# A change to a kernel

A Trainium2 kernel in Tile. Each change is traced through the code before it is run; then its result is given, and at the end why.

## The inputs

From the reference program:

~~~python
kernel_name = 'mk_sandwich_d1_jaxref_r4_050e3d'
_drawn_inputs = setup_inputs
def setup_inputs(seed: int=0):
    np.random.seed(seed)
    _w = jnp.asarray
    def _L0_attn_setup():
        import jax, jax.numpy as jnp
        import numpy as np
        H = 1024
        D = H // 4
        key = jax.random.key(seed)
        k1, k2, k3, k4, k5 = jax.random.split(key, 5)
        x = jax.random.normal(k1, (4, 1024, H), dtype=jnp.float32)
        s_in = 1.0 / np.sqrt(H)
        Wqkv = jax.random.normal(k2, (H, 3 * D), dtype=jnp.float32) * s_in
        bqkv = jax.random.normal(k3, (3 * D,), dtype=jnp.float32) * 0.01
        Wo = jax.random.normal(k4, (D, H), dtype=jnp.float32) * (1.0 / np.sqrt(D))
        bo = jax.random.normal(k5, (H,), dtype=jnp.float32) * 0.01
        return {'x': x, 'Wqkv': Wqkv, 'bqkv': bqkv, 'Wo': Wo, 'bo': bo}
    _L0_attn_in = _L0_attn_setup()
    def _L0_ffn_setup():
        import jax, jax.numpy as jnp
        import numpy as np
        D = 1024
        F = 2752
        B, S = (4, 512)
        key = jax.random.key(seed)
        k_x, k_g, k_u, k_d = jax.random.split(key, 4)
        scale = 0.02
        return {'x': jax.random.normal(k_x, (B, S, D), dtype=jnp.float32), 'W_gate': jax.random.normal(k_g, (F, D), dtype=jnp.float32) * scale, 'W_up': jax.random.normal(k_u, (F, D), dtype=jnp.float32) * scale, 'W_down': jax.random.normal(k_d, (D, F), dtype=jnp.float32) * scale}
    _L0_ffn_in = _L0_ffn_setup()
    _d = {'L0_attn_x': _L0_attn_in['x'], 'L0_attn_Wqkv': _L0_attn_in['Wqkv'], 'L0_attn_bqkv': _L0_attn_in['bqkv'], 'L0_attn_Wo': _L0_attn_in['Wo'], 'L0_attn_bo': _L0_attn_in['bo'], 'L0_ffn_W_gate': _L0_ffn_in['W_gate'], 'L0_ffn_W_up': _L0_ffn_in['W_up'], 'L0_ffn_W_down': _L0_ffn_in['W_down']}
    _x0 = _d['L0_attn_x']
    _d['L0_attn_x'] = jax.random.normal(jax.random.fold_in(jax.random.key(seed), 1), (1, 2048, 1024), dtype=_x0.dtype)
    del _x0
    return _d
def setup_inputs(seed=0):
    import zlib
    import numpy as np
    out = dict(_drawn_inputs(seed))
    spreads = {}
    factors = {}
    for name, (base, spread) in spreads.items():
        noise = np.random.default_rng([zlib.crc32(name.encode()), seed]).standard_normal(out[name].shape)
        drawn = base * np.exp(spread * noise) if base else spread * noise
        out[name] = jnp.asarray(drawn.astype(out[name].dtype))
    for name, factor in factors.items():
        out[name] = (out[name] * factor).astype(out[name].dtype)
    return out
~~~

## The kernel

This version passes the check below. Parts that the changes do not touch are left out, as marked.

~~~python
from contextlib import ExitStack, nullcontext
import concourse.bass as bass
import concourse.tile as tile
from concourse import mybir
from concourse.masks import make_identity
from concourse._compat import with_exitstack
F32 = mybir.dt.float32
F32R = mybir.dt.float32r
AF = mybir.ActivationFunctionType
ALU = mybir.AluOpType
AX = mybir.AxisListType
PSUM = bass.MemoryType.PSUM
P = 128
T = 2048
C = 1024
D = 256
F = 2752
NT = T // P
NC_ = C // P
G = 512
NG = T // G
TB = G // P
FB = F // P
FR = F - FB * P
NKB = T // P
EPS = 1e-5
NPAIR = 10
HS = ("A11", "A12", "A22", "S1", "S2", "S3", "S4")
@with_exitstack
def block_kernel(ctx, tc, x, xt, wqk, wqk_t, wv, bqk, bv, wo, bo, wgu, wlast, wd, out):
    nc = tc.nc
    def pool(name, side=None, **kw):
        return tc.alloc_tile_pool(name=name, bufs=1, side=side, reuse_waits="tile", **kw)
    def tl(p, shape, dt, name):
        return p.tile(shape, dt, tag=name, name=name, bufs=1)
    cpool = pool("const")
    ident = tl(cpool, [P, P], F32, "ident")
    make_identity(nc, ident)
    bqk_s = tl(cpool, [P, 4], F32, "bqk_s")
    bv_s = tl(cpool, [P, D], F32, "bv_s")
    bo_s = tl(cpool, [P, C], F32, "bo_s")
    mhalf = tl(cpool, [P, 16], F32, "mhalf")[:, 0:1]
    nc.vector.memset(mhalf, -0.5)
    ys = [tl(cpool, [P, 32], F32, f"ys{i}") for i in range(2 * TB)]
    NSM = 8
    small = [tl(cpool, [P, 32], F32, f"small{i}") for i in range(NSM)]
    small_n = [0]
    def small_tile():
        small_n[0] += 1
        return small[small_n[0] % NSM]
    bank_pool = pool("banks", space=PSUM)
    bank = [tl(bank_pool, [P, 512], F32, f"bank{i}") for i in range(8)]
    dram = ctx.enter_context(tc.tile_pool(name="dram", bufs=1, space=bass.MemoryType.DRAM))
    q_d = [tl(dram, [P, 2, G], F32, f"q_d{g}") for g in range(NG)]
    mr_d = [tl(dram, [P, 2 * TB], F32, f"mr_d{g}") for g in range(NG)]
    xT_d = [tl(dram, [C, G], F32, f"xT_d{g}") for g in range(NG)]
    at_d = [tl(dram, [P, C], F32, f"at_d{t}") for t in range(NT)]
    x1_d = [tl(dram, [P, C], F32, f"x1_d{t}") for t in range(NT)]
    hd = [[{n: tl(dram, [P, 512], F32, f"hd{s}_{p}_{n}") for n in HS} for p in range(NPAIR)] for s in range(2)]
    xs_d = [[tl(dram, [P, C], F32, f"xs_d{c}_{k}") for k in range(2)] for c in range(NC_ // 2)]
    td = [{n: tl(dram, [P, 512], F32, f"td{p}_{n}") for n in ("T1", "T2", "T3", "T4")} for p in range(NPAIR)]
    hr_d = [[tl(dram, [P, 512], F32, f"hr_d{s}_{k}") for k in range(2)] for s in range(2)]
    hl_d = [[tl(dram, [FR, 512], F32, f"hl_d{s}_{k}") for k in range(2)] for s in range(2)]
    a1 = tl(cpool, [P, 4, 2, 512], F32R, "a1")
    a2 = tl(cpool, [P, 8, 2, 512], F32R, "a2")
    f4 = [tl(cpool, [P, C], F32, f"f4_{i}") for i in range(5)]
    f2p = [tl(cpool, [P, C], F32, f"f2p{i}") for i in range(2)]
    f2 = [f2p[i // 2][:, (i % 2) * 512 : (i % 2) * 512 + 512] for i in range(4)] + [tl(cpool, [P, 512], F32, "f2_4")]
    rpool = pool("right", side="right")
    kx = tl(rpool, [P, 8, 2, 512], F32R, "kx")
    wvo = tl(rpool, [P, 4, 2, 512], F32R, "wvo")
    qa = tl(rpool, [P, 2, 2, 512], F32R, "qa")
    def slot(t, i):
        return t[:, i, :, :]
    def f32(ap):
        return ap.bitcast(F32)
    def split(hi, lo, src, lo_engine=None):
        nc.scalar.copy(hi, src)
        (lo_engine or nc.vector).tensor_tensor(lo, src, f32(hi), ALU.subtract)
    def norm_stats(halves, pin=None):
        s = small_tile()
        for i, h in enumerate(halves):
            b = nc.vector.bn_stats(s[:, 6 * i : 6 * i + 6], h)
            if pin:
                pin(b)
        nc.vector.bn_aggr(s[:, 12:14], s[:, 0:12])
        nc.vector.tensor_scalar(s[:, 14:15], s[:, 13:14], EPS, None, ALU.add)
        nc.gpsimd.tensor_tensor(s[:, 15:16], s[:, 14:15], mhalf, ALU.pow)
        return s[:, 12:13], s[:, 15:16], s
    def mm3(o, w, m, first, last, pin=lambda i: i):
        pin(nc.tensor.matmul(o, w[0], m[0], start=first, stop=False))
        pin(nc.tensor.matmul(o, w[0], m[1], start=False, stop=False))
        return pin(nc.tensor.matmul(o, w[1], m[0], start=False, stop=last))
    def kT(d, g):
        return slot(kx, 4 * d + g)
    late_v = []
    def vt(k, h=slice(0, 2)):
        return (a1 if k < 8 else late_v[0]).rearrange("p a b c -> p (a b c)").rearrange("p (k h d) -> p k h d", h=2, d=D)[:, k % 8, h, :]
    qst = f2[0:2]
    vst = [f2[4][:, 0:D], f2[4][:, D:]]
    wv_s = wvo.rearrange("p a b c -> p (a b c)").rearrange("p (k h d) -> p k h d", h=2, d=D)
    wqk_pool = pool("wqk", side="right")
    wqk_s = [tl(wqk_pool, [P, 8, 2, P], F32R, f"wqk{i}") for i in range(4)]
    x0_pool = pool("x0", side="right")
    xT = [tl(x0_pool, [P, 8, 2, G], F32R, "xT0"), a2]
    stage_pool = pool("stage")
    stage = [tl(stage_pool, [P, C], F32, f"stage{i}") for i in range(4)]
    wqk_raw = stage
    col_room = [f4[0:4], stage[0:2] + f4[0:2], stage, f4[0:4]]
    row_room = [f4[0:4], f4[2:4] + stage[2:4], f4[0:4], f4[0:4]]
    wv_raw = f4[4], f2p[1]
    mr_raw = [f2p[0]] * 3 + [f4[2]]
    mr = [f2p[1]] * 3 + [f4[3]]
    yg = ys[4:8]
    nws = ys[4][:, 16:20]
    nwv = f4[4][:, 256:512]
    WARM = 20
    pin = tc.keep_in_program_order
    L, R = slice(0, 512), slice(512, 1024)
    free = lambda i: i
    def load(dst, src):
        pin(nc.sync.dma_start(dst, src))
    def load_cols(g, c0, n, r):
        load(r[:, : n * G].rearrange("p (c t) -> p c t", c=n), xt[c0 * P : (c0 + n) * P, g * G : (g + 1) * G].rearrange("(c p) t -> p c t", p=P))
    def load_row(g, tb):
        t = g * TB + tb
        load(row_room[g][tb], x[t * P : (t + 1) * P, :])
    def x_parts(g, c0, n, r):
        d = xT[g % 2][:, c0 : c0 + n, :, :]
        v = r[:, : n * G].rearrange("p (c t) -> p c t", c=n)
        pin(nc.scalar.copy(d[:, :, 0, :], v))
        pin(nc.vector.tensor_tensor(d[:, :, 1, :], v, f32(d[:, :, 0, :]), ALU.subtract))
    def m_of(g, tb):
        return yg[g][:, 2 * tb : 2 * tb + 1]
    def r_of(g, tb):
        return yg[g][:, 2 * tb + 1 : 2 * tb + 2]
    def row_stats(g, tb):
        s, r = small_tile(), row_room[g][tb]
        for i, h in enumerate((L, R)):
            pin(nc.vector.bn_stats(s[:, 6 * i : 6 * i + 6], r[:, h]))
        pin(nc.vector.bn_aggr(yg[g][:, 2 * tb : 2 * tb + 2], s[:, 0:12]))
        pin(nc.vector.tensor_scalar(s[:, 14:15], r_of(g, tb), EPS, None, ALU.add))
        nc.gpsimd.tensor_tensor(r_of(g, tb), s[:, 14:15], mhalf, ALU.pow)
    def row_stats_scalar(g, tb):
        s, r = small_tile(), row_room[g][tb]
        pin(nc.scalar.activation(r, r, AF.Identity, accum_out=s[:, 0:1]))
        pin(nc.gpsimd.tensor_scalar(s[:, 1:2], s[:, 0:1], -1.0 / C, None, ALU.mult))
        pin(nc.scalar.activation(r, r, AF.Square, bias=s[:, 1:2], accum_out=s[:, 2:3]))
        pin(nc.gpsimd.tensor_scalar(m_of(g, tb), s[:, 0:1], 1.0 / C, None, ALU.mult))
        pin(nc.gpsimd.tensor_scalar(s[:, 3:4], s[:, 2:3], 1.0 / C, EPS, ALU.mult, ALU.add))
        pin(nc.gpsimd.tensor_tensor(r_of(g, tb), s[:, 3:4], mhalf, ALU.pow))
    def store_mr(g):
        load(mr_d[g], yg[g][:, 0 : 2 * TB])
    def load_mr(g):
        load(mr_raw[g], mr_d[g].rearrange("p k -> (p k)").partition_broadcast(P))
    def turn_mr(g):
        pin(nc.scalar.copy(
            mr[g].rearrange("q (k b p) -> q k b p", k=2, b=TB), mr_raw[g].rearrange("q (p b k) -> q k b p", k=2, b=TB)
        ))
    def qk(g, i, b, pin=pin):
        xg = xT[g % 2]
        for c in range(8):
            mm3(b, (wqk_s[i][:, c, 0, :], wqk_s[i][:, c, 1, :]), (xg[:, c, 0, :], xg[:, c, 1, :]), c == 0, c == 7, pin)
    def qk_out(g, i, b, pin=pin):
        s, bias = qst[i % 2], bqk_s[:, i : i + 1]
        pin(nc.vector.scalar_tensor_tensor(s, mr[g][:, L], nws[:, i : i + 1], b, ALU.mult, ALU.add))
        pin(nc.vector.tensor_tensor(s, s, mr[g][:, R], ALU.mult))
        if i < 2 or g == 0:
            dst = kT(i, g) if i < 2 else qa[:, i - 2, :, :]
            pin(nc.scalar.activation(dst[:, 0, :], s, AF.Identity, bias=bias))
            pin(nc.vector.scalar_tensor_tensor(dst[:, 1, :], s, bias, f32(dst[:, 0, :]), ALU.add, ALU.subtract))
        else:
            pin(nc.scalar.activation(s, s, AF.Identity, bias=bias))
            pin(nc.sync.dma_start(q_d[g][:, i - 2, :], s))
    def v_block(g, tb, b, pin=pin):
        xg = xT[g % 2]
        cols = slice(tb * P, (tb + 1) * P)
        for c in range(8):
            pin(nc.tensor.matmul(b, xg[:, c, 0, cols], wv_s[:, c, :, :].rearrange("p a f -> p (a f)"), start=(c == 0), stop=False))
            pin(nc.tensor.matmul(b[:, D:], xg[:, c, 1, cols], wv_s[:, c, 0, :], start=False, stop=(c == 7)))
    def v_out(g, tb, b, both=True, pin=pin):
        k, s = g * TB + tb, vst[tb % 2]
        pin(nc.vector.scalar_tensor_tensor(s, nwv, m_of(g, tb), b[:, :D], ALU.mult, ALU.add))
        if both:
            pin(nc.vector.tensor_tensor(s, b[:, D:], s, ALU.add))
        pin(nc.vector.scalar_tensor_tensor(s, s, r_of(g, tb), bv_s, ALU.mult, ALU.add))
        pin(nc.scalar.copy(vt(k, 0), s))
        pin(nc.vector.tensor_tensor(vt(k, 1), s, f32(vt(k, 0)), ALU.subtract))
    def scores(i, j, pin=lambda i: i):
        cols = slice((i % TB) * P, (i % TB + 1) * P)
        q = qa if i < TB else qs[(i // TB) % 2]
        for d in range(2):
            k = kT(d, j)
            mm3(bank[j], (q[:, d, 0, cols], q[:, d, 1, cols]), (k[:, 0, :], k[:, 1, :]), d == 0, d == 1, pin)
        nc.vector.tensor_reduce(ys[i % 4][:, j : j + 1], bank[j], AX.X, ALU.max)
    def idle_turns(n):
        for _ in range(n):
            pin(nc.tensor.transpose(bank[0][:, 0:P], ident, ident))
    def wv_pair(j):
        r = wv_raw[j // 2][:, (j % 2) * 512 : (j % 2) * 512 + 512].rearrange("p (c f) -> p c f", f=D)
        return wv_s[:, 2 * j : 2 * j + 2, 0, :], wv_s[:, 2 * j : 2 * j + 2, 1, :], r
    def load_wv(j):
        load(wv_pair(j)[2], wv[:, 2 * j : 2 * j + 2, :])
    def hi(dst, src):
        pin(nc.scalar.copy(dst, src))
    def lo(dst, src, h):
        pin(nc.vector.tensor_tensor(dst, src, f32(h), ALU.subtract))
    def wv_hi(j):
        h, _, r = wv_pair(j)
        hi(h, r)
    def wv_lo(j):
        h, l, r = wv_pair(j)
        lo(l, r, h)
    def wqk_load(i):
        load(wqk_raw[i].rearrange("p (c f) -> p c f", f=P), wqk[i])
    def wqk_split(i):
        r = wqk_raw[i].rearrange("p (c f) -> p c f", f=P)
        hi(wqk_s[i][:, :, 0, :], r)
        lo(wqk_s[i][:, :, 1, :], r, wqk_s[i][:, :, 0, :])
    vb = bank[6], bank[7], bank[4], bank[5]
    def v_part(c, kind):
        xp, wp = ((0, 0), (0, 1), (1, 0))[kind]
        for tb in range(TB):
            cols = slice(tb * P, (tb + 1) * P)
            pin(nc.tensor.matmul(vb[tb][:, :D], xT[0][:, c, xp, cols], wv_s[:, c, wp, :], start=(kind == 0 and c == 0), stop=(kind == 2 and c == 7)))
    idle_turns(WARM)
    r0 = f4[0]
    def load_wv1(c):
        load(wv_raw[0][:, c * D : (c + 1) * D], wv[:, c, :])
    for c in range(2):
        load_cols(0, c, 1, r0[:, c * G :])
        load_wv1(c)
    for j in range(1, 4):
        load_cols(0, 2 * j, 2, f4[j])
        load_wv(j)
    wqk_load(0)
    wqk_load(1)
    load(bv_s, bv.partition_broadcast(P))
    load(bqk_s, bqk)
    pin(nc.scalar.copy(ys[0][:, 0:1], mhalf))
    ones = kx[:, 1, 0, 0:P]
    pin(nc.scalar.activation(ones, ident, AF.Identity, bias=-1.0, scale=0.0))
    for c in range(2):
        h, l, r = (t[:, c, :] for t in wv_pair(0))
        pin(nc.vector.tensor_copy(h, r))
        x_parts(0, c, 1, r0[:, c * G :])
        lo(l, r, h)
        v_part(c, 0)
        if c == 0:
            idle_turns(3)
    for c in range(2):
        v_part(c, 2)
        v_part(c, 1)
    for j in range(1, 4):
        x_parts(0, 2 * j, 2, f4[j])
        wv_hi(j)
        wv_lo(j)
        for kind in (0, 1, 2):
            v_part(2 * j, kind)
            v_part(2 * j + 1, kind)
    w = f4[4]
    wsum = kx[:, 0, 0, :].rearrange("p (h d) -> p h d", h=2)
    cols1, row1 = (lambda n: load_cols(1, 2 * n, 2, col_room[1][n])), (lambda tb: load_row(1, tb))
    load_row(0, 0)
    load_row(0, 1)
    wqk_load(2)
    load_row(0, 2)
    load_row(0, 3)
    wqk_split(0)
    cols1(0)
    wqk_load(3)
    qk(0, 0, bank[0])
    wqk_split(1)
    cols1(1)
    row_stats(0, 0)
    cols1(2)
    row_stats(0, 1)
    cols1(3)
    pin(nc.gpsimd.tensor_tensor(w, w, f2p[1], ALU.add))
    pin(nc.gpsimd.tensor_tensor(w[:, L], w[:, L], w[:, R], ALU.add))
    pin(nc.gpsimd.tensor_tensor(w[:, 0:256], w[:, 0:256], w[:, 256:512], ALU.add))
    qk(0, 1, bank[1])
    wqk_split(2)
    row_stats(0, 2)
    row1(0)
    row_stats(0, 3)
    row1(1)
    store_mr(0)
    row1(2)
    x_parts(1, 0, 2, col_room[1][0])
    qk(0, 2, bank[2])
    wqk_split(3)
    load_mr(0)
    row1(3)
    def load_sum(i):
        load(col_room[1][i], wqk_t[i * P : (i + 1) * P, :])
    def take_sum(i):
        pin(nc.scalar.activation(col_room[1][i], col_room[1][i], AF.Identity, scale=-1.0, accum_out=nws[:, i : i + 1]))
    load_sum(0)
    x_parts(1, 2, 2, col_room[1][1])
    load_sum(1)
    hi(wsum[:, 0, :], w[:, 0:256])
    lo(wsum[:, 1, :], w[:, 0:256], wsum[:, 0, :])
    for k in range(2):
        pin(nc.tensor.matmul(vb[0][:, D:], ones, wsum[:, k, :], start=(k == 0), stop=(k == 1)))
    qk(0, 3, bank[3])
    for n in range(2, 4):
        x_parts(1, 2 * n, 2, col_room[1][n])
        load_sum(n)
    for tb in range(2):
        row_stats_scalar(1, tb)
        load_row(2, tb + 2)
    hi(nwv, vb[0][:, D:])
    v_out(0, 0, vb[0], False)
    turn_mr(0)
    for tb in range(1, TB):
        v_out(0, tb, vb[tb], False)
        take_sum(tb - 1)
    take_sum(TB - 1)
    load(bo_s, bo.partition_broadcast(P))
    qraw = f4[4].rearrange("p (d q) -> p d q", d=2)
    pair = [(f4[0], f4[1]), (f4[2], f4[3]), (f2p[0], f2p[1])]
    wo_s = wvo.rearrange("p a b c -> p (a b c)").rearrange("p (d h c) -> p d h c", d=2, h=2)
    pT = [a2[:, 4 * i : 4 * i + 4, :, :].rearrange("p a b c -> p (a b c)").rearrange("p (k h q) -> p k h q", h=2, q=P) for i in range(2)]
    o_s = [f2[4][:, 0:D], f2[4][:, D:]]
    EARLY = 2 * TB
    def o_of(i):
        return o_s[i % 2] if i < NT - 1 else xe[:, 0:D]
    def q_load(g):
        nc.sync.dma_start(qraw, q_d[g])
    def q_split(g, pin=lambda i: i):
        q = qs[g % 2]
        pin(nc.scalar.copy(q[:, :, 0, :], qraw))
        nc.vector.tensor_tensor(q[:, :, 1, :], qraw, f32(q[:, :, 0, :]), ALU.subtract)
    def softmax(i):
        s = ys[i % 4]
        nc.vector.tensor_reduce(s[:, 4:5], s[:, 0:4], AX.X, ALU.max)
        nc.vector.tensor_scalar(s[:, 5:6], s[:, 4:5], -1.0 / 16.0, None, ALU.mult)
        for j in range(4):
            nc.scalar.activation(p_s[:, j * 512 : j * 512 + 512], bank[j], AF.Exp, bias=s[:, 5:6], scale=1.0 / 16.0, accum_out=s[:, 8 + j : 9 + j])
        nc.vector.tensor_reduce(s[:, 12:13], s[:, 8:12], AX.X, ALU.add)
        nc.vector.reciprocal(s[:, 13:14], s[:, 12:13])
    def turn(i, j):
        b = bank[(4, 7)[j % 2]]
        for n in range(4):
            k = 4 * j + n
            nc.tensor.transpose(b[:, n * P : (n + 1) * P], p_s[:, k * P : (k + 1) * P], ident)
        d = pT[i % 2][:, 4 * j : 4 * j + 4, :, :]
        split(d[:, :, 0, :], d[:, :, 1, :], b.rearrange("p (n q) -> p n q", n=4))
    def attend(i):
        b = bank[6]
        p = pT[i % 2]
        o = o_of(i)
        if i == NT - 1:
            for k in range(NKB):
                for j, (h, l) in enumerate(((0, 0), (0, 1), (1, 0))):
                    nc.tensor.matmul(b[:, :D], p[:, k, h, :], vt(k, l), start=(k == 0 and j == 0), stop=(k == NKB - 1 and j == 2))
            nc.scalar.copy(o, b[:, :D])
            return
        for k in range(NKB):
            nc.tensor.matmul(b, p[:, k, 0, :], vt(k).rearrange("p h d -> p (h d)"), start=(k == 0), stop=False)
            nc.tensor.matmul(b[:, D:], p[:, k, 1, :], vt(k, 0), start=False, stop=(k == NKB - 1))
        nc.scalar.copy(o, b[:, :D])
        nc.vector.tensor_tensor(o, b[:, D:], o, ALU.add)
    last_o = [None, None]
    def turn_o(i, pin=lambda i: i):
        b = bank[5][:, 0:D]
        for d in range(2):
            t = pin(nc.tensor.transpose(b[:, d * P : (d + 1) * P], o_of(i)[:, d * P : (d + 1) * P], ident))
        b = b.rearrange("p (d q) -> p d q", d=2)
        last_o[0] = nc.scalar.copy(oTs[i % 2][:, :, 0, :], b)
        last_o[1] = pin(nc.vector.tensor_tensor(oTs[i % 2][:, :, 1, :], b, f32(oTs[i % 2][:, :, 0, :]), ALU.subtract))
        return t
    def proj(i):
        a = pair[i % 3][0] if i < EARLY else f4[i % 2] if i < NT - 1 else xe
        oT = oTs[i % 2]
        for h, b in ((1, bank[5]), (0, bank[7])):
            cols = slice(h * 512, h * 512 + 512)
            for d in range(2):
                m = mm3(b, (oT[:, d, 0, :], oT[:, d, 1, :]), (wo_s[:, d, 0, cols], wo_s[:, d, 1, cols]), d == 0, d == 1)
            nc.vector.scalar_tensor_tensor(a[:, cols], b, ys[i % 4][:, 13:14], bo_s[:, cols], ALU.mult, ALU.add)
        if i >= EARLY:
            nc.sync.dma_start(at_d[i], a)
        return m
    def out_stats(t, a):
        m, r, s = norm_stats([a[:, 0:512], a[:, 512:1024]], tc.keep_in_program_order if t >= EARLY else None)
        nc.gpsimd.tensor_scalar(s[:, 16:17], m, r, -1.0, ALU.mult, ALU.mult)
        return r, s
    def residual(t, a, xt, st=None, pin=lambda i: i):
        r, s = st or out_stats(t, a)
        pin(nc.scalar.activation(a, a, AF.Identity, bias=s[:, 16:17], scale=r))
        (nc.gpsimd if t >= EARLY else nc.vector).tensor_tensor(xt, xt, a, ALU.add)
        nc.sync.dma_start(x1_d[t], xt)
        m, r, s = norm_stats([xt[:, 0:512], xt[:, 512:1024]])
        nc.gpsimd.tensor_scalar(s[:, 16:17], m, r, -1.0, ALU.mult, ALU.mult)
        nc.scalar.activation(a, xt, AF.Identity, bias=s[:, 16:17], scale=r)
    cols = lambda g, n: load_cols(g, 2 * n, 2, col_room[g][n])
    parts = lambda g: [x_parts(g, 2 * n, 2, col_room[g][n]) for n in range(4)]
    cols(2, 0)
    cols(2, 1)
    load_row(2, 0)
    load_row(2, 1)
    qk_out(0, 0, bank[0])
    for tb in range(2):
        v_block(1, tb, vb[tb])
        v_out(1, tb, vb[tb])
        if tb == 0:
            row_stats_scalar(1, 2)
            qk_out(0, 1, bank[1])
    row_stats_scalar(1, 3)
    cols(2, 2)
    cols(2, 3)
    store_mr(1)
    qk_out(0, 2, bank[2])
    x_parts(2, 0, 2, col_room[2][0])
    qk_out(0, 3, bank[3])
    load_mr(1)
    x_parts(2, 2, 2, col_room[2][1])
    for tb in range(2, 4):
        v_block(1, tb, vb[tb])
        v_out(1, tb, vb[tb])
    x_parts(2, 4, 2, col_room[2][2])
    x_parts(2, 6, 2, col_room[2][3])
    turn_mr(1)
    for i in range(4):
        qk(1, i, bank[i])
        qk_out(1, i, bank[i])
        row_stats_scalar(2, i)
        load_row(3, i)
    store_mr(2)
    load_mr(2)
    stage_pool.release()
    v_pool = pool("v")
    late_v.append(tl(v_pool, [P, 4, 2, 512], F32R, "a1b"))
    for tb in range(TB):
        v_block(2, tb, vb[tb])
        v_out(2, tb, vb[tb])
        row_stats_scalar(3, tb)
        cols(3, tb)
    store_mr(3)
    turn_mr(2)
    for i in range(4):
        qk(2, i, bank[i])
        if i == 0:
            parts(3)
            load_mr(3)
        if i == 1:
            turn_mr(3)
        qk_out(2, i, bank[i])
    for i in range(4):
        qk(3, i, vb[i])
        qk_out(3, i, vb[i])
        for j in ((), (0, 1, 2), (3,), ())[i]:
            scores(0, j, pin)
# ... lines 455 to 472 left out
    def wo_split(d):
        pin(nc.scalar.copy(wo_s[:, d, 0, :], wr[d]))
        pin(nc.vector.tensor_tensor(wo_s[:, d, 1, :], wr[d], f32(wo_s[:, d, 0, :]), ALU.subtract))
    def xpose(t, a, b, banks):
        for hf in range(2):
            o = banks[hf]
            for j in range(4):
                cb = 4 * hf + j
                nc.tensor.transpose(o[:, j * P : (j + 1) * P], a[:, cb * P : (cb + 1) * P], ident)
            s = b[:, hf * 512 : hf * 512 + 512]
            nc.scalar.copy(s, o)
            d = xT_d[t // TB][hf * 512 : hf * 512 + 512, (t % TB) * P : (t % TB + 1) * P]
            nc.sync.dma_start(d.rearrange("(j p) t -> p j t", p=P), s.rearrange("p (j t) -> p j t", j=4))
    def two(t):
        return t.rearrange("p (j n) -> p j n", j=2)
    def by_half(t):
        return t.rearrange("p (j c) h n -> p j c h n", j=2)
    def load_xq(r, g, cb):
        nc.sync.dma_start(two(r), xT_d[g].rearrange("(j c p) t -> c p j t", j=2, p=P)[cb])
    def split_xq(dst, cb, r):
        d = by_half(dst)
        split(d[:, :, cb, 0, :], d[:, :, cb, 1, :], two(r))
    q2 = [qa, qb]
    a1b = late_v[0]
    XQ = {"B11": (xb, 0), "B21": (xb, 4), "T1": (kx, 0), "T3": (kx, 4), "T4": (a1, 0), "B22": (a1b, 0)}
    def xq(name, cb):
        if name == "T2":
            return q2[cb // 2][:, cb % 2, :, :]
        t, c = XQ[name]
        return t[:, c + cb, :, :]
    def split_x(name, cb, src):
        d = xq(name, cb)
        split(d[:, 0, :], d[:, 1, :], src)
    L, R = slice(0, 512), slice(512, 1024)
    def sum_x(r1, r2):
        add = lambda o, a, b, op: nc.vector.tensor_tensor(o, a, b, op)
        add(r2[:, R], r2[:, R], r2[:, L], ALU.subtract)
        add(r2[:, L], r2[:, L], r1[:, L], ALU.subtract)
        add(r1[:, L], r2[:, R], r1[:, L], ALU.add)
        add(r1[:, R], r1[:, R], r1[:, L], ALU.subtract)
    def build_x(g, cb, r1, r2):
        load_xq(r1, g, cb)
        load_xq(r2, g + 1, cb)
        split_xq(xb, cb, r1)
        split_x("B22", cb, r2[:, R])
        sum_x(r1, r2)
        split_x("T2", cb, r1[:, L])
        split_xq(kx, cb, r2)
        split_x("T4", cb, r1[:, R])
    pin = tc.keep_in_program_order
    def split_later(dst, src):
        pin(nc.scalar.copy(dst[:, :, 0, :], src))
        pin(nc.vector.tensor_tensor(dst[:, :, 1, :], src, f32(dst[:, :, 0, :]), ALU.subtract))
    def first_load(cb, r1, r2):
        load_xq(r1, 0, cb)
        load_xq(r2, 1, cb)
    def first_sums(cb, r1, r2):
        split_later(by_half(xb)[:, :, cb], two(r1))
        sum_x(r1, r2)
        nc.sync.dma_start(xs_d[cb][0], r1)
        nc.sync.dma_start(xs_d[cb][1], r2)
    class First:
        def __init__(self, dst, halves):
            self.dst, self.halves = dst, halves
        def load(self, r):
            self.r = r
            for h, d in zip((L, R), self.halves):
                nc.sync.dma_start(r[:, h], d)
        def use(self):
            if len(self.dst) == 1:
                split_later(self.dst[0], two(self.r))
                return
            for h, d in zip((L, R), self.dst):
                pin(nc.scalar.copy(d[:, 0, :], self.r[:, h]))
                pin(nc.vector.tensor_tensor(d[:, 1, :], self.r[:, h], f32(d[:, 0, :]), ALU.subtract))
    t13 = [First([by_half(kx)[:, :, cb]], (xs_d[cb][1][:, L], xs_d[cb][1][:, R])) for cb in range(4)]
    t2 = [First([q2[n]], (xs_d[2 * n][0][:, L], xs_d[2 * n + 1][0][:, L])) for n in range(2)]
    t4 = [First([a1[:, cb], a1b[:, cb]], (xs_d[cb][0][:, R], xT_d[1][(4 + cb) * P : (5 + cb) * P, :])) for cb in range(4)]
    class Ring:
        def __init__(self, tiles):
            self.idle = list(tiles)
        def get(self):
            return self.idle.pop(0)
        def free(self, t):
            self.idle.append(t)
    flat = lambda t: t.rearrange("p a b c -> p (a b c)")
    slots = Ring([])
    raws = Ring([f4[4], f2p[0], f2p[1], wr[0]])
    raws2 = Ring([])
    class Feeder:
        def __init__(self):
            self.loads, self.preps = [], []
        def pump(self):
            went = True
            while went:
                went = False
                if self.loads and self.loads[0][0]():
                    self.loads.pop(0)[1]()
                    went = True
                if self.preps and self.preps[0][0]():
                    self.preps.pop(0)[1]()
                    went = True
# ... lines 575 to 577 left out
        def need(self):
            assert self.t is not None
            return self.t
        def done(self):
            slots.free(self.t)
            self.t = None
            feed.pump()
    def w4(t):
        return t.rearrange("p (c h f) -> p c h f", h=2, f=P)
    def d4(t):
        return t.rearrange("p (x h n) -> p x h n", x=2, h=2)
    class Pair:
        def __init__(self, *src):
            self.src = src
            self.s = {}
            one, two_, three, four = Slot(), Slot(), Slot(), Slot()
            self.slot = [one, two_, three, four]
            self.at = {"A11": (one, 0), "A12": (one, 4), "S2": (two_, 0), "S1": (two_, 4), "S3": (three, 0), "S4": (three, 4), "A22": (four, 0)}
        def queue_load(self):
            feed.loads.append((lambda: len(raws.idle) >= 2, self.load))
        def load(self):
            self.r = [raws.get(), raws.get()]
            for r, w in zip(self.r, self.src):
                self.loading = nc.sync.dma_start(r.rearrange("p (c f) -> p c f", f=P), w)
            self.loaded = True
        loaded = False
        hold = None
        def put(self, slot, src, c0=0):
            if c0 == 0:
                slot.t = slots.get()
            n = src.shape[1] // P
            d = w4(slot.t)[:, c0 : c0 + n]
            split(d[:, :, 0, :], d[:, :, 1, :], src.rearrange("p (c f) -> p c f", f=P))
        def prep(self, i):
# ... lines 612 to 614 left out
            elif i == 1:
                s2 = f2[4]
                nc.vector.tensor_tensor(g1[:, L], g1[:, L], g2[:, L], ALU.subtract)
                nc.vector.tensor_tensor(g2[:, L], g2[:, L], g2[:, R], ALU.add)
                nc.vector.tensor_tensor(s2, g2[:, R], g1[:, L], ALU.subtract)
                nc.vector.tensor_tensor(g1[:, R], g1[:, R], s2, ALU.subtract)
                a, b = self.hold or (None, None)
                with tc.issue_after(a) if a else nullcontext(), tc.issue_after(b) if b else nullcontext():
# ... lines 623 to 630 left out
        def queue_prep(self, i):
            feed.preps.append((lambda: self.loaded and len(slots.idle) > 0, lambda: self.prep(i)))
    class Single(Pair):
        def __init__(self, src):
            self.src = src
            self.one = Slot()
            self.at = {"A11": (self.one, 0), "A12": (self.one, 4)}
        def queue_load(self):
            feed.loads.append((lambda: len(raws.idle) >= 1, self.load))
        def load(self):
            self.r = raws.get()
            nc.sync.dma_start(self.r.rearrange("p (c f) -> p c f", f=P), self.src)
            self.loaded = True
        def prep(self, i):
            self.put(self.one, self.r)
            raws.free(self.r)
    class Step:
        def __init__(self, t, s, half=False):
            self.src, self.half = (t, s), half
            self.slot = Slot()
        loaded = False
        def queue(self):
            feed.loads.append((lambda: len(raws.idle) >= 1, self.load))
            feed.preps.append((lambda: self.loaded and len(slots.idle) > 0, self.prep))
        def load(self):
            self.r = r = raws.get()
            t, s = self.src
            if self.half:
                nc.sync.dma_start(r[0:FR, L], t)
                nc.sync.dma_start(r[0:FR, R], s)
                nc.sync.dma_start(r[FR : 2 * FR, R], s)
            else:
                nc.sync.dma_start(r[:, L], t)
                nc.sync.dma_start(r[:, R], s)
            self.loaded = True
        def prep(self):
            self.slot.t = slots.get()
            v, r = d4(self.slot.t), self.r
            if self.half:
                nc.gpsimd.memset(f32(v[FR : 2 * FR, 1, 1, :]), 0.0)
                nc.scalar.copy(v[:, 1, 0, :], r[:, R])
                nc.vector.tensor_tensor(v[0:FR, 1, 1, :], r[0:FR, R], f32(v[0:FR, 1, 0, :]), ALU.subtract)
                split(v[0:FR, 0, 0, :], v[FR : 2 * FR, 0, 0, :], r[0:FR, L])
            else:
                split(v[:, :, 0, :], v[:, :, 1, :], two(r))
            raws.free(r)
    def mmc(o, w, m, first, last, chained, pin=lambda m: m):
        for n, (i, j) in enumerate(((0, 0), (0, 1), (1, 0))):
            one = nc.tensor.matmul(o, w[i], m[j], start=first and n == 0, stop=last and n == 2, skip_group_check=chained)
            if n == 0:
                pin(one)
    def prod(o, w, a, b, first=True, behind=None):
        slot, c0 = w.at[a]
        v = w4(slot.need())
        for cb in range(4):
            x = xq(b, cb)
            with tc.issue_after(behind) if behind and cb == 2 else nullcontext():
                mmc(o, (v[:, c0 + cb, 0, :], v[:, c0 + cb, 1, :]), (x[:, 0, :], x[:, 1, :]), first and cb == 0, cb == 3, not first)
    def add(o, a, b, op=ALU.add):
        nc.vector.tensor_tensor(o, a, b, op)
    def silu(o, a):
        nc.scalar.activation(o, a, AF.Silu)
    def gate_up(s, p, wg, wu, bg, jobs, behind=None):
# ... lines 694 to 696 left out
        def background():
            if job:
                job.pop(0)()
        def put(name, t):
            nc.sync.dma_start(hd[s][p][name], t)
# ... lines 702 to 753 left out
        add(u22, g12, g22)
        add(u12, g11, g12, ALU.subtract)
        add(u11, u22, g11, ALU.subtract)
        add(g12, g21, u11, ALU.subtract)
        put("S1", u22)
        put("S3", u12)
# ... lines 760 to 801 left out
    def load_down(p):
        for r, fb in zip(f4[0:2], (p, p + NPAIR)):
            nc.sync.dma_start(r, wd[fb * P : (fb + 1) * P, :])
    def down_weights(p):
        r1, r2 = f4[0:2]
        pin(nc.vector.tensor_tensor(r2[:, R], r2[:, R], r1[:, R], ALU.subtract))
        add(r1[:, R], r1[:, R], r1[:, L], ALU.subtract)
        add(r1[:, L], r2[:, R], r1[:, L])
        add(r2[:, L], r2[:, L], r1[:, L], ALU.subtract)
        for n, t in (("T1", r1[:, R]), ("T3", r2[:, R]), ("T2", r1[:, L]), ("T4", r2[:, L])):
            nc.sync.dma_start(td[p][n], t)
    def wd_half(fb, j):
        return wd[fb * P : fb * P + (P if fb < FB else FR), j * 512 : j * 512 + 512]
    class Down:
        def __init__(self, s):
            def steps(a, t):
                return [Step(t(p), hd[s][p][a]) for p in range(NPAIR)]
            def rest(k, j):
                return [Step(wd_half(2 * NPAIR, j), hr_d[s][k]), Step(wd_half(FB, j), hl_d[s][k], True)]
# ... lines 821 to 832 left out
        def queue(self):
            for _, _, steps in self.groups:
                for st_ in steps:
                    st_.queue()
    def mm_step(o, step, t, first, last, chained, pin=lambda m: m, part=slice(0, 512), place=None):
        v = d4(step.slot.need())
        cols = slice(t * P, (t + 1) * P)
        o = o[:, place or part]
        if step.half:
            pin(nc.tensor.matmul(o, v[:, 1, 0, cols], v[:, 0, 0, part], start=first, stop=False, skip_group_check=chained))
            nc.tensor.matmul(o, v[:, 1, 1, cols], v[:, 0, 0, part], start=False, stop=last, skip_group_check=chained)
        else:
            mmc(o, (v[:, 1, 0, cols], v[:, 1, 1, cols]), (v[:, 0, 0, part], v[:, 0, 1, part]), first, last, chained, pin)
    PARTS = slice(0, 256), slice(256, 512)
# ... lines 847 to 870 left out
    def finish(t, s, yt, spare=None, kept=False, parted=False):
# ... lines 872 to 882 left out
        nc.scalar.activation(yt[:, R], yt[:, R], AF.Identity, bias=s[:, 16:17])
        nc.vector.tensor_scalar(yt[:, L], yt[:, L], s[:, 12:13], None, ALU.subtract)
        o = yt if kept else xt_
        for i, h in enumerate((L, slice(512, 768), slice(768, 1024)) if parted else (L, R)):
            nc.vector.scalar_tensor_tensor(o[:, h], yt[:, h], s[:, 15:16], xt_[:, h], ALU.mult, ALU.add)
            (nc.sync if spare is None or i % 2 == 0 else nc.scalar).dma_start(out[t * P : (t + 1) * P, h], o[:, h])
# ... lines 889 to 892 left out
        def background():
            if job:
                job.pop(0)()
        parted = TB - 1 if s else None
        def stats(k, h):
            if k == parted:
                for q in (2 * h, 2 * h + 1):
                    stats_of_part(k, q)
            else:
                nc.vector.bn_stats(ys[k][:, 6 * h : 6 * h + 6], y[k][:, (L, R)[h]])
        def stats_of_part(k, q):
            nc.vector.bn_stats(ys[k][:, 6 * q : 6 * q + 6], y[k][:, 256 * q : 256 * q + 256])
        def copy(k, h, b):
            nc.scalar.copy(y[k][:, (L, R)[h]], b)
        def onto(k, h, b):
            add(y[k][:, (L, R)[h]], b, y[k][:, (L, R)[h]])
        def after_p1(t):
            copy(t, 0, A[t])
        def after_p2(t):
            onto(t, 0, B[t])
            stats(t, 0)
        def after_p6(t):
            copy(t, 1, A[t])
        def after_p7(t):
            copy(TB + t, 1, A[t])
            onto(TB + t, 1, B[t])
        def after_p4(t):
            copy(TB + t, 0, A[t])
            stats(TB + t, 0)
        def after_rest(t):
            onto(TB + t, 1, A[t])
            stats(TB + t, 1)
            finish((2 * s + 1) * TB + t, ys[TB + t], y[TB + t], x1[TB + t])
# ... lines 926 to 943 left out
    X, Y = bank[0:4], bank[4:8]
    half = []
    for s in range(2):
# ... lines 947 to 963 left out
        dn.queue()
    room = [(f4[2], f4[3]), (wr[1], xe)]
    sts = {}
    for i in range(NT):
# ... lines 968 to 972 left out
        if i == NT - 1:
            for f in order[:2]:
                f.use()
            for f, r in zip(order[4:6], f4[2:4]):
                f.load(r)
        if more:
            scores(i + 1, 0)
# ... lines 980 to 998 left out
        if i == NT - 1:
            for f in order[2:5]:
                f.use()
            for f, r in zip(order[6:8], (wr[1], f4[1])):
                f.load(r)
        if i > 0:
            turn_o(i - 1)
# ... lines 1006 to 1019 left out
        if i == NT - 2:
# ... lines 1021 to 1023 left out
            order = [t2[0], t13[0], t13[1], t13[2], t2[1], t13[3]] + t4
            spare = f4[2], f4[3], wr[1], xe
            for f, r in zip(order, spare):
                f.load(r)
    turned = turn_o(NT - 1, pin)
    projected = proj(NT - 1)
    order[8].load(f4[2])
    spool.release()
    xipool = pool("xi")
    xi = [p_s[:, 0:C], p_s[:, C:]] + [tl(xipool, [P, C], F32, f"xi{i}") for i in range(2)]
    y = f4[0:4] + xi
    tmp = [xi[i // 2][:, (i % 2) * 512 : (i % 2) * 512 + 512] for i in range(8)]
    half[0][0][0][1].hold = last_o[0].ins, last_o[1].ins
# ... lines 1037 to 1041 left out
    def late(p):
        return EARLY + p - 1 if 1 <= p <= NT - EARLY else None
    def ahead(p):
        if p == 0:
            with tc.issue_after(last_o[0].ins):
                for n in range(5, 8):
                    order[n].use()
                    if n == 5:
                        order[9].load(f4[3])
            return
        if late(p - 1):
            xpose(late(p - 1), *f4[2:4], Y[0:2])
        if late(p):
            nc.sync.dma_start(f4[2], at_d[late(p)])
            nc.sync.dma_start(f4[3], x[late(p) * P : (late(p) + 1) * P, :])
        down_weights(p - 1)
    def behind(p):
        if p == 0:
            for n in range(8, 10):
                order[n].use()
            raws2.free(wr[1])
            raws2.free(bo_s)
        with tc.issue_after(pairs[1][0].loading.ins) if p == 0 else nullcontext():
            load_down(p)
        if late(p):
            residual(late(p), *f4[2:4])
    for s in range(2):
        pairs, rest, dn = half[s]
# ... lines 1070 to 1078 left out
        def next_x(cb):
            r1, r2 = raws2.get(), raws2.get()
            build_x(2, cb, r1, r2)
            raws2.free(r1)
            raws2.free(r2)
# ... lines 1084 to 1101 left out
def kernel(L0_attn_x, L0_attn_Wqkv, L0_attn_bqkv, L0_attn_Wo, L0_attn_bo, L0_ffn_W_gate, L0_ffn_W_up, L0_ffn_W_down):
# ... lines 1103 to 1105 left out
    def blocks(w):
        return w.reshape(NC_, P, -1, P).transpose(2, 1, 0, 3)
    x, w, b = np.asarray(L0_attn_x), np.asarray(L0_attn_Wqkv), np.asarray(L0_attn_bqkv)
    wgt, wut = np.asarray(L0_ffn_W_gate).T, np.asarray(L0_ffn_W_up).T
    arrays = {
        "x": x.reshape(T, C),
        "xt": x.reshape(T, C).T,
        "wqk": blocks(np.concatenate([w[:, D : 2 * D], w[:, :D]], axis=1)),
        "wqk_t": np.concatenate([w[:, D : 2 * D], w[:, :D]], axis=1).T,
        "wv": w[:, 2 * D :].reshape(NC_, P, D).transpose(1, 0, 2),
        "bqk": np.concatenate([b[D : 2 * D], b[:D]]).reshape(4, P).T,
        "bv": b[2 * D :],
# ... lines 1118 to 1125 left out
    args = [nc.dram_tensor(n, a.shape, mybir.dt.from_np(a.dtype), kind="ExternalInput").ap() for n, a in arrays.items()]
    out = nc.dram_tensor("out", (T, C), F32, kind="ExternalOutput").ap()
# ... lines 1128 to 1132 left out
~~~

## The check

Each version is built for the chip and then run in the instruction-level simulator with its race detector on. The run must end, and the outputs must be finite and agree with the reference within bounds. A version can fail by a data race, a semaphore race, a deadlock, NaN or inf, wrong values, a read of memory that it has not written, or a refusal by the build. The simulator fills memory that was never written with NaN and refuses most reads of bytes that still belong to an earlier tile. Tile gives a tile its slot at its first write; tiles of one tag take their slots in the order in which the code first writes them, while other ready work may be reordered; a deadlock over slots is found when the kernel is built.

## Change 1, to the kernel above

~~~diff
--- before.py
+++ after.py
@@ -227,10 +227,15 @@
     r0 = f4[0]
     def load_wv1(c):
         load(wv_raw[0][:, c * D : (c + 1) * D], wv[:, c, :])
-    for c in range(2):
-        load_cols(0, c, 1, r0[:, c * G :])
+    HALF = G // 2
+    halves = slice(0, HALF), slice(HALF, G)
+    load(r0[:, halves[0]], xt[0:P, halves[0]])
+    load_wv1(0)
+    load(r0[:, halves[1]], xt[0:P, halves[1]])
+    for c in range(1, 4):
+        load_cols(0, c, 1, f4[c // 2][:, (c % 2) * G :])
         load_wv1(c)
-    for j in range(1, 4):
+    for j in range(2, 4):
         load_cols(0, 2 * j, 2, f4[j])
         load_wv(j)
     wqk_load(0)
@@ -240,18 +245,23 @@
     pin(nc.scalar.copy(ys[0][:, 0:1], mhalf))
     ones = kx[:, 1, 0, 0:P]
     pin(nc.scalar.activation(ones, ident, AF.Identity, bias=-1.0, scale=0.0))
-    for c in range(2):
-        h, l, r = (t[:, c, :] for t in wv_pair(0))
-        pin(nc.vector.tensor_copy(h, r))
-        x_parts(0, c, 1, r0[:, c * G :])
+    for c in range(4):
+        h, l, r = (t[:, c % 2, :] for t in wv_pair(c // 2))
+        if c < 2:
+            pin(nc.vector.tensor_copy(h, r))
+        if c == 0:
+            for q in halves:
+                pin(nc.scalar.copy(xT[0][:, 0, 0, q], r0[:, q]))
+            for q in halves:
+                pin(nc.vector.tensor_tensor(xT[0][:, 0, 1, q], r0[:, q], f32(xT[0][:, 0, 0, q]), ALU.subtract))
+        else:
+            x_parts(0, c, 1, f4[c // 2][:, (c % 2) * G :])
+        if c >= 2:
+            hi(h, r)
         lo(l, r, h)
-        v_part(c, 0)
-        if c == 0:
-            idle_turns(3)
-    for c in range(2):
-        v_part(c, 2)
-        v_part(c, 1)
-    for j in range(1, 4):
+        for kind in (0, 2, 1):
+            v_part(c, kind)
+    for j in range(2, 4):
         x_parts(0, 2 * j, 2, f4[j])
         wv_hi(j)
         wv_lo(j)
~~~

### Trace

1. Hunks, in order.
   - Hunk 1, first part: `load_cols(0, 0, 1, r0[:, 0:])` becomes two loads, `load(r0[:, halves[0]], xt[0:P, halves[0]])` and the same with `halves[1]`, with `load_wv1(0)` between them. Touches `f4[0]` columns 0 to 511. New names: `HALF`, `halves`.
   - Hunk 1, second part: `for c in range(1, 4)` loads blocks into `f4[c // 2]` and calls `load_wv1(c)`. Touches `f4[0]`, `f4[1]`, `f4[4]`.
   - Hunk 1, third part: the pair loop becomes `range(2, 4)`.
   - Hunk 2, first part: the split loop runs c = 0..3. Block 0 is split in halves; blocks 2 and 3 take `hi(h, r)` on ScalarE. Touches `xT[0]`, `wv_s`.
   - Hunk 2, second part: `v_part(c, kind)` runs with kinds (0, 2, 1) per c, and `idle_turns(3)` is gone. Touches banks 4 to 7, and bank 0 no longer at that point.
   - Hunk 2, third part: the last split loop becomes `range(2, 4)`.

2. Do the two half loads bring the right bytes? `G` = 512, so `HALF` = 256 and `halves` are 0:256 and 256:512. The old load for g = 0, c0 = 0, n = 1 took `xt[0:128, 0:512]` into `r0[:, :512]`. The new pair writes [128, 256] from columns 0:256 and [128, 256] from 256:512. Together they cover the same 512 columns with no overlap, so nothing in block 0 is left unwritten.

3. Where do blocks 1 to 3 land?
   - c = 1: `f4[0][:, 512:]`, and `load_cols` takes `r[:, :512]`, so columns 512:1024, source rows 128:256.
   - c = 2: `f4[1][:, 0:]`, columns 0:512, source rows 256:384.
   - c = 3: `f4[1][:, 512:]`, columns 512:1024, source rows 384:512.
   The removed j = 1 load put `xt` rows 256:512 into `f4[1]` as (c t) with c = 2, which is block 2 in columns 0:512 and block 3 in 512:1024. The placement is identical. j = 2, 3 still fill `f4[2]` and `f4[3]` with blocks 4 to 7.

4. Does `load_wv1` for c = 2, 3 stay in bounds and match the reader? `wv_raw[0]` is `f4[4]`, 1024 columns. c = 2 writes 512:768 and c = 3 writes 768:1024. `wv_pair(1)` reads `wv_raw[0][:, 512:1024]` as (c f) with f = 256, so index 0 is columns 512:768 and index 1 is 768:1024. These are `wv[:, 2, :]` and `wv[:, 3, :]`, as `load_wv(1)` delivered. The later GpSimd sum `tensor_tensor(w, w, f2p[1], ALU.add)` reads all of `f4[4]` and `f2p[1]`. `load_wv(2)` and `load_wv(3)` fill both halves of `f2p[1]`, so every column of that sum has a writer.

5. Which slices does the split loop name?
   - c = 0: `wv_pair(0)` at index 0 gives `wv_s[:, 0, 0, :]`, `wv_s[:, 0, 1, :]` and raw columns 0:256.
   - c = 1: the same pair, index 1.
   - c = 2: `wv_pair(1)`, index 0, gives `wv_s[:, 2, ...]`.
   - c = 3: `wv_s[:, 3, ...]`.
   The first two write h by `nc.vector.tensor_copy(h, r)`. For c = 2 and 3 that is skipped, so is h written before `lo(l, r, h)` reads it? `if c >= 2: hi(h, r)` stands directly above `lo`. It runs on ScalarE and `lo` on VectorE, a tracked read after write that Tile orders with a semaphore. The two conditions are complementary, so each c gets exactly one writer of h.

6. Is block 0 of `xT[0]` complete in both parts? The first q loop copies `r0[:, q]` into `xT[0][:, 0, 0, q]` for both halves. The second subtracts it into `xT[0][:, 0, 1, q]`. All operands are [128, 256] in SBUF. ScalarE and VectorE both write SBUF, and the F32R destination with an F32 view of the high part is the form `x_parts` has. The matmul columns of `v_part` are 128 wide: tb 0, 1 lie in half 0 and tb 2, 3 in half 1, and both halves are written in code before `v_part(0, 0)`. c = 1..3 call `x_parts(0, c, 1, f4[c // 2][...])`, whose destination `xT[0][:, c:c+1]` and source offsets agree with step 3.

7. Can the accumulation groups be disturbed? `start` is true only for kind 0, c = 0, and (0, 2, 1) puts kind 0 first. Each tb has its own bank: 6, 7, 4, 5. The Trainium skill's PSUM page says a `first_mm` matmul clears the written bits of the whole bank over the quadrants it writes. Those four starts hit four different banks before any other product in that bank. Next come kinds 2 and 1 of c = 0, then c = 1, 2, 3 in full. At the end, c = 7 with kind 2 is the last call, since the `range(2, 4)` loop keeps (0, 1, 2) with `v_part(2 * j + 1, kind)` second. So `stop` falls on the final matmul of each bank.

8. Is every product counted once? c = 0..3 take three kinds each in the new loop; c = 4..7 take three each from j = 2, 3. That is 24 calls, equal to the old 2 + 4 + 18. Kind 2 reads `xT` part 1 and `wv_s` part 0; kind 1 reads part 0 and part 1. All four parts of block c are produced before that c's calls. Only the order of the sums moves, a rounding change.

9. Does the removed `idle_turns(3)` carry any wait or data? It transposes `ident` into `bank[0][:, 0:P]`, whose content nobody reads; `qk(0, 0, bank[0])` opens with start. `idle_turns(WARM)` remains. No product waits on the removed ones.

10. Could pinned orders form a cycle?
    - Sync issues the loads into rooms with no earlier reader.
    - ScalarE: two half copies, x1, x2, `hi` 2, x3, `hi` 3, then j = 2.
    - VectorE: h0, two half subtractions, l0, h1, x1 low, l1, x2 low, l2, and onward.
    Each VectorE item waits only on ScalarE items earlier in code, and the TensorE items only on both. The next writers of the rooms, `load_row(0, 0)` into `f4[0]` and `load_row(0, 1)` into `f4[1]`, come after every reader in code, and those readers never wait on these loads. All waits point backwards in program order, so no cycle closes.

11. Do the new names collide? `halves` elsewhere is a parameter of `norm_stats` and of `First.__init__`; the later list is `half`. The loop variables `q`, `h`, `l`, `r` do not overwrite the functions `hi` and `lo`. `r0` remains `f4[0]`, and `w` and `cols` are bound later. Left-out lines are not judged here. No tile was added, so space is unchanged.

12. Weighing: addresses, coverage, start and stop flags and cross-engine order all close. The riskiest new access is the low-part subtraction for c = 2, 3, which needs h from ScalarE; `if c >= 2: hi(h, r)` ahead of `lo(l, r, h)` closes it. The forecast is that the version runs to the end with matching values.

Verdict before the run: it passes the check (chance of passing: 96 in 100).

### Result

The version passed the check.

## Why change 1 passed

A near version read memory that it had not written, or went out of bounds:

~~~text
RuntimeError: Attempt to read data for sbuf tensor f4_4_343 (id: 33) accessed memory that's uninitialized
~~~

From that version to this one:

~~~diff
--- before.py
+++ after.py
@@ -227,5 +227,5 @@
     r0 = f4[0]
     def load_wv1(c):
-        load(wv_raw[c // 2][:, (c % 2) * D : (c % 2 + 1) * D], wv[:, c, :])
+        load(wv_raw[0][:, c * D : (c + 1) * D], wv[:, c, :])
     HALF = G // 2
     halves = slice(0, HALF), slice(HALF, G)
@@ -248,5 +248,6 @@
     for c in range(4):
         h, l, r = (t[:, c % 2, :] for t in wv_pair(c // 2))
-        pin(nc.vector.tensor_copy(h, r))
+        if c < 2:
+            pin(nc.vector.tensor_copy(h, r))
         if c == 0:
             for q in halves:
@@ -256,4 +257,6 @@
         else:
             x_parts(0, c, 1, f4[c // 2][:, (c % 2) * G :])
+        if c >= 2:
+            hi(h, r)
         lo(l, r, h)
         for kind in (0, 2, 1):
~~~

The easiest place to break is the raw `wv` data of blocks 2 and 3. The split loop takes it through `wv_pair(c // 2)`. For c = 2 and 3 that is `wv_raw[0]`, which is `f4[4]`, at columns 512:768 and 768:1024, because `wv_pair(j)` selects with `wv_raw[j // 2]` and j is 1.

The line that keeps it right is `load(wv_raw[0][:, c * D : (c + 1) * D], wv[:, c, :])`. With D = 256 it writes exactly those columns, replacing what `load_wv(1)` had delivered.

The near version wrote `wv_raw[c // 2][:, (c % 2) * D : (c % 2 + 1) * D]`. There c = 2 and 3 went to `f2p[1]` columns 0:512, leaving `f4[4]` columns 512:1024 without a writer. Its message names `f4_4` as read while uninitialized. The first reader in code is likely `nc.vector.tensor_copy(h, r)` at c = 2. The message does not name the instruction.

The rule is that bytes which a copy or a subtraction reads, as here, need a writer before their first read; it comes from the check and the message. Moving the high part of blocks 2 and 3 to `hi(h, r)` changes the engine, and would not have filled those bytes.

The sums stay whole too: 12 + 12 `v_part` calls, the opening one with start and `v_part(7, 2)` with stop.

On a chip. No chip run of this version is shown, and a pass in the simulator leaves that open.

The trace in hindsight. The forecast was right. Step 4 decided it: it worked out the columns that `load_wv1` writes for c = 2 and 3 and matched them to `wv_pair(1)`, exactly where the near version failed. Step 12 ranked the low-part subtraction for c = 2, 3 as the riskiest new access, while the near run shows the raw load to be the proven one; step 4 had already closed it. Step 7 places the start and stop flags correctly, and step 8 counts correctly: 24 calls against the old 2 + 4 + 18. One clause of step 10 is false as written: VectorE items do not wait only on ScalarE items, since `nc.vector.tensor_copy(h, r)` for c = 0 and 1 waits on the load of the raw `wv` columns. That wait also points backwards in program order, so the conclusion of step 10 stands. The pass settles the doubts about a cycle in step 10 and about rounding in step 8 for the simulator. No step rested on left-out lines.

To carry over. When a loader indexed per pair is replaced by one indexed per block, compute the buffer and columns for each new index and compare them with what the unchanged reader's own index formula selects.
